# A change to a kernel

A Trainium2 kernel in raw Bass. Each change is traced through the code before it is run; then its result is given, and at the end why.

## The inputs

The reference program's inputs, by name, type and shape:

~~~text
x: float32 [8, 100, 256]
ctx_2048: float32 [8, 1444, 256]
mask_BxSxS2_ff0: float32 [8, 100, 1444]
mask_BxS2_bk0: bool [8, 1444]
L0_xattn_decay: float32 []
L0_xattn_W_in: float32 [256, 256]
L0_xattn_b_in: float32 [256]
L0_xattn_W_out: float32 [256, 256]
L0_xattn_b_out: float32 [256]
L0_xattn_gamma: float32 [256]
L0_xattn_beta: float32 [256]
L0_ffn_gate_weight: float32 [16, 256]
L0_ffn_gate_up_weights: float32 [16, 352, 256]
L0_ffn_down_weights: float32 [16, 256, 176]
L0_ffn_shared_gate_up: float32 [704, 256]
L0_ffn_shared_down: float32 [256, 352]
L1_ffn_gate_weight: float32 [8, 256]
L1_ffn_gate_lora_A: float32 [16, 256]
L1_ffn_gate_lora_B: float32 [8, 16]
L1_ffn_gate_up_proj: float32 [8, 256, 256]
L1_ffn_down_proj: float32 [8, 128, 256]
L1_ffn_gup_lora_A: float32 [8, 16, 256]
L1_ffn_gup_lora_B: float32 [8, 256, 16]
L1_ffn_down_lora_A: float32 [8, 16, 128]
L1_ffn_down_lora_B: float32 [8, 256, 16]
L2_xattn_Wq: float32 [256, 256]
L2_xattn_bq: float32 [256]
L2_xattn_Wk: float32 [256, 256]
L2_xattn_bk: float32 [256]
L2_xattn_Wv: float32 [256, 256]
L2_xattn_bv: float32 [256]
L2_ffn_gate_weight: float32 [32, 256]
L2_ffn_gate_up_proj: float32 [32, 192, 256]
L2_ffn_down_proj: float32 [32, 256, 96]
L2_ffn_similarity: float32 [32, 32]
L3_ffn_Wr: float32 [32, 256]
L3_ffn_U: float32 [32, 256, 16]
L3_ffn_V: float32 [32, 16, 256]
L3_ffn_attr: float32 [32, 32]
L3_ffn_Wa: float32 [1, 32]
~~~

## The kernel

This version passes the check below. Parts that the changes do not touch are left out, as marked.

~~~python
from contextlib import ExitStack
import numpy as np
import concourse.bass as bass
from concourse import mybir
F32 = mybir.dt.float32
BF16 = mybir.dt.bfloat16
U32 = mybir.dt.uint32
U8 = mybir.dt.uint8
ACT = mybir.ActivationFunctionType
ALU = mybir.AluOpType
AX = mybir.AxisListType
B, Q, D, T = 8, 100, 256, 1444
TOK = B * Q
DM = D // 128
HT = TOK // 2
PAST = T - Q
HEADS, HD = 16, 16
SETS, GRP, PAD = 4, 4, 32
VW = HD + 1
LN_EPS = 1e-5
FAR = -1.0e30
FULL = PAST // 128
NCH = 12
CA = (T - FULL * 128) // 2
CB = (PAST - FULL * 128, Q)
AW = T // 3 + 1
# ... lines 27 to 29 left out
        self.name, self.E, self.K, self.C, self.shared, self.gated = name, experts, top, chunks, shared, gated
        self.rep = 128 // experts
        self.cols = DM * (2 if gated else 1) * 128
FFN0 = Ffn("l0", 16, 4, 25, shared=3)
FFN1 = Ffn("l1", 8, 2, 8)
# ... lines 35 to 39 left out
def xn_count(name, b=B):
    return NORMS.index(name) * B + b
# ... lines 42 to 45 left out
def w_count(r):
    return ROUTERS.index(r) * 2 + 2
class Chain:
    def __init__(self, eng, sem):
        self.eng, self.sem, self.n, self.base = eng, sem, 0, 0
    def add(self, ins):
        ins.then_inc(self.sem, 1)
        self.n += 1
    def wait(self):
        self.eng.wait_ge(self.sem, self.base + self.n)
    def link(self, ins):
        self.add(ins)
        self.wait()
    def enter(self, i, first, per):
        self.base = (i - first) * per
        self.n0 = self.n
# ... lines 62 to 65 left out
def build(nc, d, out):
    ctx = ExitStack()
    with ctx:
        def sb(name, shape, dt=F32):
            return ctx.enter_context(nc.sbuf_tensor("sb_" + name, shape, dt))
        sems = {}
        def sem(name):
            if name not in sems:
                sems[name] = ctx.enter_context(nc.semaphore(name))
            return sems[name]
        x = sb("x", [Q, B, D])
        xn = sb("xn", [Q, B, D])
        xnT = sb("xnT", [128, DM, TOK])
        yT = sb("yT", [128, DM, TOK])
        ident = sb("ident", [128, 128])
        flip = sb("flip", [128, 128])
        identb = sb("identb", [Q, Q], BF16)
# ... lines 83 to 88 left out
        rstd = sb("rstd", [Q, B])
        wgu = [sb(f"wgu{i}", [128, FFN0.cols]) for i in range(2)]
# ... lines 91 to 146 stand in the diff
        first = ar(6440, B * 16, Q).rearrange("p (b j i) -> p b j i", b=B, j=4)
# ... lines 148 to 150 left out
        moved = ar(6700, B * 4, Q).rearrange("p (b j) -> p b j", b=B)
# ... lines 152 to 165 stand in the diff
        vn2 = [ar(5776 + 3072 * i, 3072).rearrange("p (c d) -> p c d", c=NCH) for i in range(2)]
        bias = [ar(11920 + T * i, T, Q) for i in range(2)]
# ... lines 168 to 178 left out
        ssum = ar(26772, 1, Q)
# ... lines 180 to 185 stand in the diff
                sp.dma_start(dst, src, **kw).then_inc(sem(name), 16)
            load("in_x", x[:, :, :], d["x"].rearrange("b q d -> q b d"))
# ... lines 188 to 194 stand in the diff
            load("in_l0w", bout_b, d["b_out"].partition_broadcast(Q))
            load("in_l0w", gam_b, d["gamma"].partition_broadcast(Q))
# ... lines 197 to 209 stand in the diff
            load("in_lora", bdn, d["dnB"])
            load("in_lora", glA, d["glA"])
# ... lines 212 to 215 left out
            sp.wait_ge(sem("zeroed"), 4)
            for e in range(8):
                s = slice(16 * e, 16 * e + 16)
                load("in_blk", bblk[s, :, :].rearrange("p c (g n) -> p c g n", g=2)[:, :, :, s],
                     d["gupB"][e].rearrange("r c g f -> r c g f"))
# ... lines 221 to 229 stand in the diff
                        k = c % 2
                    if not isinstance(c, int) or c >= 2:
                        sp.wait_ge(sem(f.name + "_gu_done"), 2 * c - 2)
                    sp.dma_start(wgu[k][:, 0:f.cols], gu(c)).then_inc(sem(f"{f.name}_wgu{k}"), 16)
                    if not isinstance(c, int) or c >= 2:
                        sp.wait_ge(sem(f.name + "_down_done"), 2 * c - 2)
                    sp.dma_start(wd[k][:, :], dn(c)).then_inc(sem(f"{f.name}_wd{k}"), 16)
                head = 3 if f.C % 2 else 2
                for c in range(head):
                    chunk(c, None)
                if f.C - head > 2:
                    with sp.Fori(0, (f.C - head) // 2) as i:
                        c = i * 2 + head
                        chunk(c, head % 2)
                        chunk(c + 1, (head + 1) % 2)
                else:
                    for c in range(head, f.C):
                        chunk(c, None)
            def dram_chunks(name):
# ... lines 249 to 274 stand in the diff
                    .then_inc(sem(f"{name}_in{k}"), 16)
                sp.dma_start(vn2[k][:, 0:FULL, :], d["ctx"][bass.ds(b, 1), 0:FULL * 128, :]
                             .rearrange("a (c p) d -> p (a c) d", p=128)).then_inc(sem(f"{name}_in{k}"), 16)
                at = FULL * 128
# ... lines 279 to 288 left out
            sp.wait_ge(sem("w_ready"), w_count("l1r"))
# ... lines 290 to 297 left out
            sp.wait_ge(sem("w_ready"), w_count("l2r"))
# ... lines 299 to 309 left out
        def _(pool):
            ch = Chain(pool, sem("pool_own"))
            def wait_register(name, value):
                pool.wait_ge(sem(name), value)
                pool.sem_inc(sem("pool_turns"), 1)
            pool.memset(mhalf[:, :], -0.5).then_inc(sem("mhalf_set"), 1)
            pool.memset(bblk[:, :, :], 0.0).then_inc(sem("zeroed"), 1)
# ... lines 317 to 324 stand in the diff
            pool.affine_select(out=farb[:, :], in_=farb[:, :], pattern=[[-1, Q]], compare_op=ALU.is_ge, fill=FAR,
                               base=0, channel_multiplier=1).then_inc(sem("far_ready"), 1)
            def norm(name):
                pool.wait_ge(sem("stat"), NORMS.index(name) + 1)
                ch.link(pool.tensor_scalar(rstd[:, :], mv[:, :, 1], LN_EPS, None, ALU.add))
# ... lines 330 to 355 stand in the diff
                    wait_register("l1_out", b + 1)
                n = 128 if c < FULL else CA
                pool.tensor_copy(vaug[k][0:n, c, :, 0:HD], vnat[0:n, c, :].rearrange("p (h v) -> p h v", h=HEADS))\
                    .then_inc(sem("l1_vaug"), 1)
                if c == NCH - 1:
                    pool.wait_ge(sem("l1_vaug"), b * NCH + NCH)
                    pool.sem_inc(sem("l1_vfree"), 1)
            def masks(b, nk):
                for h in range(HEADS):
                    wait_register("l1_exp", (b * HEADS + h) * 4 + 8)
                    tail = pr[h % 2][0:CA, FULL:NCH, :]
                    pool.affine_select(out=tail, in_=tail, pattern=[[-CA, 2], [1, Q]], compare_op=ALU.is_ge, fill=0.0,
# ... lines 368 to 378 stand in the diff
                masks(b, 1)
# ... lines 380 to 401 left out
        @block.scalar
# ... lines 403 to 409 stand in the diff
                for j in range(2):
# ... lines 411 to 420 left out
                        .then_inc(sem("w_ready"), 1)
            def ffn(f):
# ... lines 423 to 425 left out
                if f.gated:
                    head = 3 if f.C % 2 else 2
# ... lines 428 to 433 left out
                for m in range(DM):
                    act.wait_ge(sem(f.name + "_down_done"), 2 * f.C)
# ... lines 436 to 479 stand in the diff
            transposed("n5")
            def single(name):
                act.sem_inc(sem(name + "_pt"), 3)
                def body(b, k):
                    act.wait_ge(sem(name + "_max"), b + 1)
                    act.activation(pb[k], sc, ACT.Exp, bias=nmx, accum_out=ssum).then_inc(sem(name + "_exp"), 1)
# ... lines 486 to 512 left out
        @block.tensor
# ... lines 514 to 531 stand in the diff
                if c >= 2:
                    pe.wait_ge(sem("merged"), 2 * (c - 1))
# ... lines 534 to 537 left out
                last.then_inc(sem("lora"), 1)
# ... lines 539 to 559 stand in the diff
                for m in range(DM):
# ... lines 561 to 564 left out
                    pe.wait_ge(sem("xn"), xn_count(name, b + 1))
# ... lines 566 to 589 left out
            def ffn(f):
                nm = f.name
                def gu(c, k, hf):
# ... lines 593 to 597 left out
                    for w in range(2 if f.gated else 1):
                        for m in range(DM):
                            at = (m * 2 + w) * 128 if f.gated else m * 128
# ... lines 601 to 618 left out
                head = 3 if f.C % 2 else 2
                for c in range(head):
                    chunk(c, c % 2, c - 1 if c else None, (c - 1) % 2, c == 1)
                if f.C - head > 2:
                    with pe.Fori(0, (f.C - head) // 2) as i:
                        k0 = head % 2
                        c = i * 2 + head
                        n0 = i + (head // 2 + 1)
# ... lines 627 to 633 left out
                for b in range(B):
# ... lines 635 to 637 left out
                    if b % 2:
                        last.then_inc(sem(nm + "_back"), 1)
            transposes("n2")
            router("n2", "l0", FFN0, 0)
# ... lines 642 to 715 stand in the diff
            ffn(FFN1)
# ... lines 717 to 734 left out
            def single(name, new):
# ... lines 736 to 748 left out
                def values(b, k):
                    pe.wait_ge(sem(name + "_p"), b + 1)
                    at = 0
# ... lines 752 to 783 left out
            pe.wait_ge(sem("w_ready"), w_count("l2r"))
# ... lines 785 to 790 left out
            pe.wait_ge(sem("w_ready"), w_count("l3r"))
# ... lines 792 to 796 left out
        def _(dve):
            ch = Chain(dve, sem("dve_own"))
# ... lines 799 to 817 stand in the diff
            for c in range(FFN1.C):
                dve.wait_ge(sem("lora"), c + 1)
                k = 2 + 2 * (c % 2)
                dve.scalar_tensor_tensor(mgu[:, c, :], ps[:, k, :], 2.0, mgu[:, c, :], ALU.mult, ALU.add).then_inc(sem("merged"), 1)
                dve.scalar_tensor_tensor(mdn[:, c, :], ps[:, k + 1, 0:D], 2.0, mdn[:, c, :], ALU.mult, ALU.add).then_inc(sem("merged"), 1)
# ... lines 823 to 843 left out
            def norm(name, src=x):
                stats(name, src)
                for b in range(B):
                    dve.tensor_scalar(xn[:, b, :], src[:, b, :], mv[:, b, 0:1], rstd[:, b:b + 1], ALU.subtract, ALU.mult)\
# ... lines 848 to 860 stand in the diff
            dve.wait_ge(sem("xn"), xn_count("n0"))
            for j in range(4):
                add(dve.tensor_tensor(xn[:, 2 * j:2 * j + 2, :], xn[:, 2 * j:2 * j + 2, :], ps[0:Q, j, :].rearrange("q (b d) -> q b d", b=2), ALU.add))
            ch.wait()
            link(dve.tensor_tensor(xn[:, :, :], xn[:, :, :], bc(bout_b.unsqueeze(1), [Q, B, D]), ALU.add))
            norm("n1", xn)
            dve.wait_ge(sem("xn"), xn_count("n1"))
# ... lines 868 to 870 left out
            def router(r, f):
# ... lines 872 to 882 left out
                src = v3(rl) if r == "l3r" else v3(rp)
# ... lines 884 to 941 left out
                dve.wait_ge(sem("w_ready"), w_count(r))
# ... lines 943 to 948 left out
            def ffn(f):
                nm = f.name
# ... lines 951 to 962 left out
                head = 3 if f.C % 2 else 2
                if f.C - head <= 2:
                    head = f.C
# ... lines 966 to 977 left out
                for j in range(4):
# ... lines 979 to 983 left out
                    else:
# ... lines 985 to 1023 stand in the diff
            norm("n4")
# ... lines 1025 to 1099 left out
        per, f = 128 // experts, f2 // 2
# ... lines 1101 to 1116 left out
    ctx = a["ctx_2048"]
# ... lines 1118 to 1148 left out
~~~

## The check

Each version is built for the chip and then run in the instruction-level simulator with its race detector on. The run must end, and the outputs must be finite and agree with the reference within bounds. A version can fail by a data race, a semaphore race, a deadlock, NaN or inf, wrong values, a read of memory that it has not written, or a refusal by the build. The simulator fills memory that was never written with NaN and refuses most reads of bytes that still belong to an earlier tile. The race detector takes semaphore waits and drains, with what follows from them, as order. Queue order serves between TensorE's matmuls and transposes, except in the row-tile case below; on another engine it does not order a compute instruction's write after an earlier compute instruction's read, whatever the distance. It also counts as data races, when nothing orders them, two engines on one PSUM bank and 32-partition quadrant, reads included; two matmuls from different row tiles of one tiling mode into one bank and quadrant; and two Pool instructions in which different Q7 cores both read or both write the same 16 partitions, the cores being counted from each operand's start partition. A wait on an engine's compute instruction covers its earlier compute instructions. Most reads of SBUF or PSUM bytes last written under another tensor's name are refused, padding included.

## Change 1, to the kernel above

~~~diff
--- before.py
+++ after.py
@@ -91,56 +91,59 @@
         wd = [sb(f"wd{i}", [128, D]) for i in range(2)]
         sg = [sb(f"sg{i}", [128, HT]) for i in range(2)]
         hb = [sb(f"hb{i}", [128, HT]) for i in range(2)]
-        mgu = sb("mgu", [128, FFN1.C, FFN1.cols])
-        mdn = sb("mdn", [128, FFN1.C, D])
         gate = {0: sb("gate0", [128, DM, 16]), 1: sb("gate1", [128, DM, 8]),
                 2: sb("gate2", [128, DM, 32]), 3: sb("gate3", [128, DM, 32])}
         awcol = sb("awcol", [128, 1])
         awmat = sb("awmat", [128, 128])
         simb = sb("simb", [128, 128])
-        arena = sb("arena", [128, 29400])
+        arena = sb("arena", [128, 38912])
+        parts = nc.dram_tensor("parts", (3, B, D, T), BF16).ap()
+        merged_gu = nc.dram_tensor("merged_gu", (FFN1.C, 128, FFN1.cols), F32).ap()
+        merged_dn = nc.dram_tensor("merged_dn", (FFN1.C, 128, D), F32).ap()
         def ar(at, n, p=128):
             return arena[0:p, at:at + n]
         ps = ctx.enter_context(nc.psum_tensor("ps", [128, 8, 512], F32))
-        nat = [ar(3072 * i, 3072).rearrange("p (c d) -> p c d", c=NCH) for i in range(3)]
-        crow = ar(9300, T, 1)
-        krow = ar(10800, T, 1)
-        orow = ar(12300, T, 1)
-        ccol = ar(13800, NCH)
-        dk = ar(13846, 2, 1)
-        cflip = ar(13820, NCH)
-        csum = ar(13840, 2)
-        wkv = ar(13850, DM * B).rearrange("p (m b) -> p m b", m=DM)
-        s1 = ar(13870, DM * B).rearrange("p (m b) -> p m b", m=DM)
-        s1r = ar(13900, DM * B * Q).rearrange("p (m b q) -> p m b q", m=DM, b=B)
-        winT = ar(15600, DM * D).rearrange("p (m e) -> p m e", m=DM)
-        woutT = ar(16200, DM * D).rearrange("p (m e) -> p m e", m=DM)
-        bin_c = ar(16800, DM)
-        bout_b = ar(16810, D, Q)
-        gam_b = ar(17070, D, Q)
-        bet_b = ar(17330, D, Q)
-        ones1 = ar(17600, 128)
-        agup = ar(17800, D)
-        bblk = ar(18060, 2048).rearrange("p (c n) -> p c n", c=FFN1.C)
-        adn = ar(20110, 1024).rearrange("p (c n) -> p c n", c=FFN1.C)
-        bdn = ar(21140, D)
-        glA = ar(21400, D, 16)
-        glB = ar(21660, 8, 16)
-        sim1 = ar(21700, 32, 32)
-        attr_r = ar(21740, 32)
-        wa_b = ar(21780, 32)
-        aw_t = ar(21820, 32)
-        rl = ar(22000, B * 32, Q)
-        rp = ar(22260, B * 32, Q)
-        rmx = ar(22520, B, Q)
-        rsum = ar(22530, B, Q)
-        v8 = ar(22540, B * 8, Q).rearrange("p (b k) -> p b k", b=B)
-        i8 = ar(22610, B * 8, Q).bitcast(U32).rearrange("p (b k) -> p b k", b=B)
-        if8 = ar(22680, B * 8, Q).rearrange("p (b k) -> p b k", b=B)
-        rw = ar(22750, B * 32, Q)
-        rsel = ar(23010, B * 32, Q)
-        wrep = ar(23270, B * 128, Q).rearrange("p (b n) -> p b n", b=B)
-        rtmp = ar(24300, B * 128, Q)
+        ct = [ar(1444 * i, T) for i in range(3)]
+        part = [ar(4332 + 2166 * i, 2166).bitcast(BF16).rearrange("p (t k) -> p t k", t=3) for i in range(3)]
+        rest = [ar(10830 + 1444 * i, T) for i in range(2)]
+        crow = ar(13718, T)
+        krow = ar(15162, T)
+        orow = ar(16606, T)
+        prod = ar(18050, T)
+        dk = ar(19850, 2)
+        csum = ar(19840, 2)
+        wkv = ar(19850, DM * B).rearrange("p (m b) -> p m b", m=DM)
+        s1 = ar(19870, DM * B).rearrange("p (m b) -> p m b", m=DM)
+        s1r = ar(19900, DM * B * Q).rearrange("p (m b q) -> p m b q", m=DM, b=B)
+        winT = ar(21600, DM * D).rearrange("p (m e) -> p m e", m=DM)
+        woutT = ar(22200, DM * D).rearrange("p (m e) -> p m e", m=DM)
+        bin_c = ar(22800, DM)
+        bout_b = ar(22810, D, Q)
+        gam_b = ar(23070, D, Q)
+        bet_b = ar(23330, D, Q)
+        ones1 = ar(23600, 128)
+        agup = ar(23800, D)
+        bblk = ar(24060, 2048).rearrange("p (c n) -> p c n", c=FFN1.C)
+        adn = ar(26110, 1024).rearrange("p (c n) -> p c n", c=FFN1.C)
+        bdn = ar(27140, D)
+        glA = ar(27400, D, 16)
+        glB = ar(27660, 8, 16)
+        sim1 = ar(27700, 32, 32)
+        attr_r = ar(27740, 32)
+        wa_b = ar(27780, 32)
+        aw_t = ar(27820, 32)
+        mgu = ar(31000, FFN1.C * FFN1.cols).rearrange("p (c n) -> p c n", c=FFN1.C)
+        mdn = ar(31000 + FFN1.C * FFN1.cols, FFN1.C * D).rearrange("p (c n) -> p c n", c=FFN1.C)
+        rl = ar(28000, B * 32, Q)
+        rp = ar(28260, B * 32, Q)
+        rmx = ar(28520, B, Q)
+        rsum = ar(28530, B, Q)
+        v8 = ar(28540, B * 8, Q).rearrange("p (b k) -> p b k", b=B)
+        i8 = ar(28610, B * 8, Q).bitcast(U32).rearrange("p (b k) -> p b k", b=B)
+        if8 = ar(28680, B * 8, Q).rearrange("p (b k) -> p b k", b=B)
+        rw = ar(28750, B * 32, Q)
+        rsel = ar(29010, B * 32, Q)
+        wrep = ar(29270, B * 128, Q).rearrange("p (b n) -> p b n", b=B)
         oh = ar(0, B * 8 * 32, Q)
         cand = ar(2100, B * 16 * 32, Q)
         pick = ar(6300, B * 16, Q).rearrange("p (b j i) -> p b j i", b=B, j=4)
@@ -152,14 +155,15 @@
         w8 = ar(6740, B * 8, Q).rearrange("p (b k) -> p b k", b=B)
         secT = ar(6810, TOK)
         scand = ar(7700, B * 128, Q)
-        kpad = [ar(5776 * i, 5776).rearrange("p (s k) -> p s k", s=SETS) for i in range(2)]
-        khi = [ar(11552 + 2888 * i, 2888).bitcast(BF16).rearrange("p (s k) -> p s k", s=SETS) for i in range(2)]
-        vnat = ar(17328, 3072).rearrange("p (c d) -> p c d", c=NCH)
-        vaug = [ar(20400 + 3264 * i, 3264).rearrange("p (c h v) -> p c h v", c=NCH, h=HEADS) for i in range(2)]
-        pr = [ar(26928 + 1200 * i, 1200).rearrange("p (c q) -> p c q", c=NCH) for i in range(2)]
-        xq = [sb(f"xq{i}", [Q, SETS, GRP, PAD]) for i in range(2)]
-        qa = [sb(f"qa{i}", [128, SETS, Q], BF16) for i in range(2)]
-        qb = [sb(f"qb{i}", [128, SETS, Q]) for i in range(2)]
+        kstk = [ar(11552 * i, 11552).bitcast(BF16).rearrange("p (h k) -> p h k", h=HEADS) for i in range(2)]
+        vnat = ar(23104, 3072).rearrange("p (c d) -> p c d", c=NCH)
+        vaug = [ar(26176 + 3264 * i, 3264).rearrange("p (c h v) -> p c h v", c=NCH, h=HEADS) for i in range(2)]
+        pr = [ar(32704 + 1200 * i, 1200).rearrange("p (c q) -> p c q", c=NCH) for i in range(2)]
+        qs = [ar(35104 + 800 * i, 800).bitcast(BF16).rearrange("p (h q) -> p h q", h=HEADS) for i in range(2)]
+        xs = [ar(36704 + 768 * i, 768, Q).bitcast(BF16).rearrange("p (h t r) -> p h t r", h=HEADS, t=6) for i in range(2)]
+        xr = ar(38240, D, Q).rearrange("p (h r) -> p h r", h=HEADS)
+        nm = [ar(38496 + 8 * i, 8, Q).bitcast(BF16) for i in range(2)]
+        ot = ar(38512, SETS * Q)
         den = sb("den", [Q, HEADS])
         att = sb("att", [Q, HEADS, HD])
         ctT = [ar(2888 * i, 2888).rearrange("p (m k) -> p m k", m=DM) for i in range(2)]
@@ -180,6 +184,19 @@
         rsm = ar(26774, 1, Q)
         anym = [ar(26776 + 2 * i, 1, Q) for i in range(2)]
         block = ctx.enter_context(nc.Block())
+        def v_load(eng, b):
+            eng.dma_start(vnat[:, 0:FULL, :], d["ctx"][bass.ds(b, 1), 0:FULL * 128, :]
+                          .rearrange("a (c p) d -> p (a c) d", p=128)).then_inc(sem("in_vnat"), 16)
+            eng.dma_start(vnat[0:CA, FULL:NCH, :], d["ctx"][bass.ds(b, 1), FULL * 128:T, :]
+                          .rearrange("a (c p) d -> p (a c) d", p=CA)).then_inc(sem("in_vnat"), 16)
+        def stack_loads(eng, b, k, s):
+            h = slice(GRP * s, GRP * s + GRP)
+            at = 0
+            for n in (3, 2, 1):
+                for t in range(n):
+                    src = parts[t, bass.ds(b, 1), GRP * HD * s:GRP * HD * (s + 1), :].rearrange("a (h r) k -> (a r) h k", r=HD)
+                    eng.dma_start(kstk[k][at:at + HD, h, :], src).then_inc(sem(f"in_stk{k}{s}"), 16)
+                    at += HD
         @block.sync
         def _(sp):
             def load(name, dst, src, **kw):
@@ -188,7 +205,7 @@
             load("in_const", ident[:, :], d["ident"])
             load("in_const", flip[:, :], d["flip"])
             load("in_const", iota[:, :], d["iota"].partition_broadcast(Q))
-            load("in_decay", dk[0:1, 0:1], d["decay"])
+            load("in_decay", dk[:, 0:1], d["decay"].partition_broadcast(128))
             load("in_l0w", winT, d["winT"].rearrange("(m p) e -> p m e", p=128))
             load("in_l0w", woutT, d["woutT"].rearrange("(m p) e -> p m e", p=128))
             load("in_l0w", bin_c, d["b_in"])
@@ -197,13 +214,10 @@
             load("in_l0w", bet_b, d["beta"].partition_broadcast(Q))
             for n in range(4):
                 load("in_gate", gate[n][:, :, :], d[f"gate{n}T"].rearrange("(m p) e -> p m e", p=128))
-            def nat_load(b):
-                head = T - 11 * 128
-                sp.dma_start(nat[b % 3][:, 0:11, :], d["ctx"][b, head:T, :].rearrange("(c p) d -> p c d", p=128))\
-                    .then_inc(sem(f"in_nat{b % 3}"), 16)
-                sp.dma_start(nat[b % 3][0:head, 11, :], d["ctx"][b, 0:head, :]).then_inc(sem(f"in_nat{b % 3}"), 16)
-            for b in range(3):
-                nat_load(b)
+            def ct_load(u):
+                sp.dma_start(ct[u % 3], d["ctxT"][u // DM, (u % DM) * 128:(u % DM) * 128 + 128, :]).then_inc(sem(f"in_ct{u % 3}"), 16)
+            for u in range(3):
+                ct_load(u)
             load("in_lora", mgu[:, :, :], d["l1_gu"].rearrange("c p n -> p c n"))
             load("in_lora", mdn[:, :, :], d["l1_dn"].rearrange("c p n -> p c n"))
             load("in_lora", agup, d["gupA"])
@@ -221,9 +235,16 @@
                 load("in_blk", adn[s, :, s], d["dnA"][e])
             for j in range(4):
                 load("in_blk", simb[32 * j:32 * j + 32, 32 * j:32 * j + 32], d["sim"])
-            for b in range(3, B):
-                sp.wait_ge(sem("nat_used"), b - 2)
-                nat_load(b)
+            for u in range(DM * B):
+                sp.wait_ge(sem("kl_done"), u + 1)
+                sp.dma_start(parts[:, u // DM, (u % DM) * 128:(u % DM) * 128 + 128, :].rearrange("t p k -> p t k"), part[u % 3])\
+                    .then_inc(sem(f"parts_out{u % 3}"), 16)
+                if u + 3 < DM * B:
+                    sp.wait_ge(sem("rest_done"), u + 1)
+                    ct_load(u + 3)
+            sp.wait_ge(sem("merged"), 2 * FFN1.C)
+            sp.dma_start(merged_gu.rearrange("c p n -> p c n"), mgu).then_inc(sem("merged_out"), 16)
+            sp.dma_start(merged_dn.rearrange("c p n -> p c n"), mdn).then_inc(sem("merged_out"), 16)
             def ffn_loads(f, gu, dn):
                 def chunk(c, k):
                     if k is None:
@@ -249,26 +270,21 @@
                 return (lambda c: d[name + "_gu"][bass.ds(c, 1), :, :].rearrange("a p n -> p (a n)"),
                         lambda c: d[name + "_dn"][bass.ds(c, 1), :, :].rearrange("a p n -> p (a n)"))
             ffn_loads(FFN0, *dram_chunks("l0"))
-            sp.wait_ge(sem("w_ready"), w_count("l0"))
-            sp.wait_ge(sem("pad_ones"), 2)
-            def l1_loads(b, k):
-                sp.wait_ge(sem("l1_out"), b + 1)
-                for g in range(GRP):
-                    sp.dma_start(kpad[k][32 * g:32 * g + HD, :, :],
-                                 d["ctxT"][bass.ds(b, 1), :, :].rearrange("a (s g r) k -> g (a r) s k", s=SETS, g=GRP)[g])\
-                        .then_inc(sem(f"in_kpad{k}"), 16)
-                sp.wait_ge(sem("l1_vfree"), b + 1)
-                sp.dma_start(vnat[:, 0:FULL, :], d["ctx"][bass.ds(b, 1), 0:FULL * 128, :]
-                             .rearrange("a (c p) d -> p (a c) d", p=128)).then_inc(sem("in_vnat"), 16)
-                sp.dma_start(vnat[0:CA, FULL:NCH, :], d["ctx"][bass.ds(b, 1), FULL * 128:T, :]
-                             .rearrange("a (c p) d -> p (a c) d", p=CA)).then_inc(sem("in_vnat"), 16)
-            with sp.Fori(0, B // 2) as i:
-                b = i * 2
-                l1_loads(b, 0)
-                l1_loads(b + 1, 1)
-            sp.wait_ge(sem("merged"), 2 * FFN1.C)
-            ffn_loads(FFN1, lambda c: mgu[:, bass.ds(c, 1), :].rearrange("p a n -> p (a n)"),
-                      lambda c: mdn[:, bass.ds(c, 1), :].rearrange("p a n -> p (a n)"))
+            sp.wait_ge(sem("l1_vfree"), 1)
+            v_load(sp, 1)
+            with sp.Fori(0, (B - 2) // 2) as i:
+                for k in range(2):
+                    b = i * 2 + (k + 2)
+                    sp.wait_ge(sem("l1_vfree"), b)
+                    sp.sem_inc(sem("sp_turns"), 1)
+                    v_load(sp, b)
+                    for s in range(SETS):
+                        sp.wait_ge(sem("l1_sc"), b * (3 * HEADS) + 3 * GRP * (s + 1))
+                        sp.sem_inc(sem("sp_turns"), 1)
+                        stack_loads(sp, b, k, s)
+            sp.wait_ge(sem("merged_out"), 32)
+            ffn_loads(FFN1, lambda c: merged_gu[bass.ds(c, 1), :, :].rearrange("a p n -> p (a n)"),
+                      lambda c: merged_dn[bass.ds(c, 1), :, :].rearrange("a p n -> p (a n)"))
             def single_loads(name, b, k, masked):
                 sp.wait_ge(sem(name + "_o"), b + 1)
                 sp.dma_start(ctT[k][:, :, :], d["ctxT"][bass.ds(b, 1), :, :].rearrange("a (m p) k -> p (a m) k", p=128))\
@@ -317,8 +333,7 @@
             pool.memset(adn[:, :, :], 0.0).then_inc(sem("zeroed"), 1)
             pool.memset(simb[:, :], 0.0).then_inc(sem("zeroed"), 1)
             pool.memset(ones1, 1.0).then_inc(sem("zeroed"), 1)
-            for k in range(2):
-                pool.memset(xq[k][:, :, :, :], 0.0).then_inc(sem("xq_zero"), 1)
+            pool.memset(ot, 0.0).then_inc(sem("zeroed"), 1)
             pool.wait_ge(sem("in_const"), 48)
             ch.link(pool.tensor_copy(identb[:, :], ident[0:Q, 0:Q]))
             ch.link(pool.memset(farb[:, :], 0.0))
@@ -330,26 +345,18 @@
                 pool.tensor_tensor(rstd[:, :], rstd[:, :], mhalf[:, :], ALU.pow).then_inc(sem("rstd"), 1)
                 pool.wait_ge(sem("rstd"), NORMS.index(name) + 1)
             pool.wait_ge(sem("mhalf_set"), 1)
-            norm("n0")
-            norm("n1")
-            norm("n2")
-            norm("n3")
-            pool.wait_ge(sem("w_ready"), w_count("l0"))
-            for k in range(2):
-                for g in range(GRP):
-                    ch.link(pool.memset(kpad[k][32 * g:32 * g + VW, :, :], 1.0))
-                pool.memset(vaug[k][:, :, :, HD], 1.0).then_inc(sem("pad_ones"), 1)
-            pool.wait_ge(sem("pad_ones"), 2)
-            pool.wait_ge(sem("xn"), xn_count("n3"))
-            pool.wait_ge(sem("xq_zero"), 2)
             def prepare_queries(b, k):
-                pool.wait_ge(sem("l1_q"), b * 2 + 1)
-                for g in range(GRP):
-                    pool.dma_start(khi[k][32 * g:32 * g + HD, :, :],
-                                   d["ctxT"][bass.ds(b, 1), :, :].rearrange("a (s g r) k -> g (a r) s k", s=SETS, g=GRP)[g])\
-                        .then_inc(sem(f"in_khi{k}"), 16)
-                pool.tensor_copy(xq[k][:, :, :, 0:HD], xn[:, bass.ds(b, 1), :]
-                                 .rearrange("q a (s g r) -> q (a s) g r", s=SETS, g=GRP)).then_inc(sem("l1_xq"), 1)
+                pool.wait_ge(sem("l1_q"), b * 6 + 3)
+                src = xn[:, bass.ds(b, 1), :].rearrange("q a (h r) -> q (a h) r", h=HEADS)
+                at = 0 if isinstance(b, int) else b
+                pool.tensor_copy(xs[k][:, :, 0:3, :], src.unsqueeze(2).broadcast_to([Q, HEADS, 3, HD])).then_inc(sem("l1_xs"), 1)
+                wait_register("l1_xs", b * 4 + 1)
+                pool.tensor_tensor(xr, src, xs[k][:, :, 0, :], ALU.subtract).then_inc(sem("l1_xs"), 1)
+                wait_register("l1_xs", b * 4 + 2)
+                pool.tensor_copy(xs[k][:, :, 3:5, :], xr.unsqueeze(2).broadcast_to([Q, HEADS, 2, HD])).then_inc(sem("l1_xs"), 1)
+                wait_register("l1_xs", b * 4 + 3)
+                pool.tensor_tensor(xs[k][:, :, 5, :], xr, xs[k][:, :, 3, :], ALU.subtract).then_inc(sem("l1_xs"), 1)
+                wait_register("l1_xs", b * 4 + 4)
             def copy_values(b, k, c):
                 if c == 0:
                     wait_register("in_vnat", b * 32 + 32)
@@ -368,11 +375,29 @@
                                        base=PAST - FULL * 128, channel_multiplier=-1).then_inc(sem("l1_masked"), 1)
                     if nk is not None and h < NCH:
                         copy_values(b + 1, nk, h)
-            pool.sem_inc(sem("l1_vfree"), 1)
+            for u in range(DM * B):
+                pool.wait_ge(sem("km_done"), u + 1)
+                pool.tensor_tensor(part[u % 3][:, 2, :], rest[u % 2], part[u % 3][:, 1, :], ALU.subtract).then_inc(sem("kl_done"), 1)
+            norm("n0")
+            norm("n1")
+            norm("n2")
+            pool.wait_ge(sem("w_ready"), w_count("l0"))
+            for n in range(3):
+                pool.wait_ge(sem(f"parts_out{n}"), 16 * ((DM * B + 2 - n) // 3))
+            pool.wait_ge(sem("merged_out"), 32)
+            for k in range(2):
+                pool.memset(kstk[k][96:97, :, :], 1.0).then_inc(sem("stack_ones"), 1)
+                pool.wait_ge(sem("stack_ones"), k + 1)
+            for k in range(2):
+                pool.memset(vaug[k][:, :, :, HD], 1.0).then_inc(sem("value_ones"), 1)
+                pool.wait_ge(sem("value_ones"), k + 1)
+            pool.wait_ge(sem("in_vnat"), 32)
+            for c in range(NCH):
+                copy_values(0, 0, c)
+            norm("n3")
+            pool.wait_ge(sem("xn"), xn_count("n3"))
             prepare_queries(0, 0)
             prepare_queries(1, 1)
-            for c in range(NCH):
-                copy_values(0, 0, c)
             with pool.Fori(0, (B - 2) // 2) as i:
                 b = i * 2
                 prepare_queries(b + 2, 0)
@@ -403,7 +428,18 @@
         def _(act):
             ch = Chain(act, sem("act_own"))
             act.wait_ge(sem("in_decay"), 16)
-            act.activation(dk[0:1, 1:2], dk[0:1, 0:1], ACT.Sigmoid).then_inc(sem("decayed"), 1)
+            act.activation(dk[:, 1:2], dk[:, 0:1], ACT.Sigmoid).then_inc(sem("decayed"), 1)
+            act.sem_inc(sem("l1_exp"), 4)
+            act.sem_inc(sem("l1_q"), 13)
+            for u in range(DM * B + 1):
+                if u < DM * B:
+                    act.wait_ge(sem(f"in_ct{u % 3}"), 16 * (u // 3 + 1))
+                    if u >= 3:
+                        act.wait_ge(sem(f"parts_out{u % 3}"), 16 * (u // 3))
+                    act.activation(part[u % 3][:, 0, :], ct[u % 3], ACT.Copy).then_inc(sem("kh_done"), 1)
+                if u:
+                    act.wait_ge(sem("rest_done"), u)
+                    act.activation(part[(u - 1) % 3][:, 1, :], rest[(u - 1) % 2], ACT.Copy).then_inc(sem("km_done"), 1)
             act.wait_ge(sem("aw_dot"), 1)
             act.activation(awcol[:, :], aw_t[:, 0:1], ACT.Sigmoid).then_inc(sem("aw_sig"), 1)
             def transposed(name, dst=xnT):
@@ -436,44 +472,54 @@
                     act.activation(yT[:, m, 0:HT], ps[:, 4 + 2 * m, 0:HT], ACT.Copy).then_inc(sem(f.name + "_yT"), 1)
             transposed("n2")
             router("l0", FFN0)
+            act.wait_ge(sem("w_ready"), w_count("l0"))
+            for n in range(3):
+                act.wait_ge(sem(f"parts_out{n}"), 16 * ((DM * B + 2 - n) // 3))
+            act.wait_ge(sem("merged_out"), 32)
+            v_load(act, 0)
+            for k in range(2):
+                for s in range(SETS):
+                    stack_loads(act, k, k, s)
             ffn(FFN0)
-            def l1_queries(b, k, dst, name):
-                act.wait_ge(sem("l1_" + name + "_tr"), b + 1)
-                act.activation(dst[k][:, :, :], ps[:, 7, 0:SETS * Q].rearrange("p (s q) -> p s q", s=SETS), ACT.Copy)\
-                    .then_inc(sem("l1_q"), 1)
-            def l1_exps(b):
+            def query_copies(b, k):
+                for n in range(2):
+                    act.wait_ge(sem("l1_qtr"), b * 2 + (n + 1))
+                    act.activation(qs[k][0:96, 8 * n:8 * n + 8, :],
+                                   ps[0:96, 7, :].bitcast(BF16)[:, 0:8 * Q].rearrange("p (h q) -> p h q", h=8), ACT.Copy)\
+                        .then_inc(sem("l1_q"), 1)
+            def max_copy(b, k, s):
+                act.wait_ge(sem("l1_mtr"), b * SETS + (s + 1))
+                act.activation(qs[k][96:97, GRP * s:GRP * s + GRP, :],
+                               ps[96:97, 7, 0:GRP * Q].rearrange("p (h q) -> p h q", h=GRP), ACT.Copy).then_inc(sem("l1_q"), 1)
+            def exps(b, h):
+                n = b * HEADS + h
+                act.wait_ge(sem("l1_pv"), n + 1)
+                for j in range(3):
+                    act.wait_ge(sem("l1_sc"), n * 3 + (j + 1 + 6 * HEADS))
+                    for c0, c1, rows in (((0, 4, 128),), ((4, 8, 128),), ((8, 10, 128), (10, 12, CA)))[j]:
+                        act.activation(pr[h % 2][0:rows, c0:c1, :],
+                                       ps[0:rows, 3 + j, (c0 - 4 * j) * Q:(c1 - 4 * j) * Q].rearrange("p (c q) -> p c q", q=Q),
+                                       ACT.Exp, scale=HD ** -0.5).then_inc(sem("l1_exp"), 1)
+            def batch(b, k, ahead):
+                if ahead:
+                    query_copies(b + 1, 1 - k)
                 for h in range(HEADS):
-                    n = b * HEADS + h
-                    act.wait_ge(sem("l1_pv"), n + 1)
-                    for j in range(3):
-                        act.wait_ge(sem("l1_sc"), n * 3 + (j + 1))
-                        if j < 2:
-                            act.activation(pr[h % 2][:, 4 * j:4 * j + 4, :],
-                                           ps[:, 3 + j, 0:4 * Q].rearrange("p (c q) -> p c q", c=4), ACT.Exp, scale=HD ** -0.5)\
-                                .then_inc(sem("l1_exp"), 1)
-                        else:
-                            act.activation(pr[h % 2][:, 8:10, :],
-                                           ps[:, 5, 0:2 * Q].rearrange("p (c q) -> p c q", c=2), ACT.Exp, scale=HD ** -0.5)\
-                                .then_inc(sem("l1_exp"), 1)
-                            act.activation(pr[h % 2][0:CA, 10:12, :],
-                                           ps[0:CA, 5, 2 * Q:4 * Q].rearrange("p (c q) -> p c q", c=2), ACT.Exp, scale=HD ** -0.5)\
-                                .then_inc(sem("l1_exp"), 1)
-            act.sem_inc(sem("l1_exp"), 4)
-            act.sem_inc(sem("l1_q"), 3)
-            l1_queries(0, 0, qa, "qa")
-            l1_queries(0, 0, qb, "qb")
+                    if ahead and h and h % GRP == 0:
+                        max_copy(b + 1, 1 - k, h // GRP - 1)
+                    exps(b, h)
+                act.wait_ge(sem("l1_pv"), b * HEADS + (HEADS + 2))
+                for g in range(GRP):
+                    act.activation(ot[32 * g:32 * g + VW, :], ps[32 * g:32 * g + VW, 6, 0:SETS * Q], ACT.Copy).then_inc(sem("l1_ot"), 1)
+                if ahead:
+                    max_copy(b + 1, 1 - k, SETS - 1)
+            query_copies(0, 0)
+            for s in range(SETS):
+                max_copy(0, 0, s)
             with act.Fori(0, (B - 2) // 2) as i:
-                b = i * 2
-                l1_queries(b + 1, 1, qa, "qa")
-                l1_exps(b)
-                l1_queries(b + 1, 1, qb, "qb")
-                l1_queries(b + 2, 0, qa, "qa")
-                l1_exps(b + 1)
-                l1_queries(b + 2, 0, qb, "qb")
-            l1_queries(B - 1, 1, qa, "qa")
-            l1_exps(B - 2)
-            l1_queries(B - 1, 1, qb, "qb")
-            l1_exps(B - 1)
+                batch(i * 2, 0, True)
+                batch(i * 2 + 1, 1, True)
+            batch(B - 2, 0, True)
+            batch(B - 1, 1, False)
             transposed("n4")
             router("l1r", FFN1)
             ffn(FFN1)
@@ -514,18 +560,8 @@
         def _(pe):
             def mm(o, l, r, start, stop, **kw):
                 return pe.matmul(o, l, r, start=start, stop=stop, **kw)
-            pe.wait_ge(sem("c_row"), 1)
-            pe.wait_ge(sem("zeroed"), 4)
-            for c in range(NCH):
-                n = 128 if c < 11 else T - 11 * 128
-                at = 10 - c if c < 11 else c
-                last = mm(ps[0:n, 0, at:at + 1], crow[0:1, c * 128:c * 128 + n], ones1[0:1, 0:1], True, True)
-            last.then_inc(sem("c_col"), 1)
+            pe.wait_ge(sem("zeroed"), 5)
             pe.wait_ge(sem("in_const"), 48)
-            pe.wait_ge(sem("c_col_sb"), 2)
-            n = T - 11 * 128
-            mm(ps[:, 1, 0:11], flip[:, :], ccol[:, 0:11], True, True)
-            mm(ps[0:n, 1, 11:12], flip[0:n, 128 - n:128], ccol[0:n, 11:12], True, True).then_inc(sem("c_flip"), 1)
             pe.wait_ge(sem("in_lora"), 9 * 16)
             pe.wait_ge(sem("in_blk"), 20 * 16)
             for c in range(FFN1.C):
@@ -539,21 +575,11 @@
             for m in range(DM):
                 last = mm(ps[:, 6, m * 8:m * 8 + 8], glA[:, m * 128:m * 128 + 128], glB, True, True)
             last.then_inc(sem("lora_gate"), 1)
-            pe.wait_ge(sem("c_ready"), 1)
-            mm(ps[:, 1, 32:33], ones1[:, :], csum[:, 0:1], True, True).then_inc(sem("csum_ready"), 1)
-            for b in range(B):
-                pe.wait_ge(sem(f"in_nat{b % 3}"), 32 * (b // 3 + 1))
-                for m in range(DM):
-                    for c in range(NCH):
-                        n = 128 if c < 11 else T - 11 * 128
-                        last = mm(ps[:, 7, m * B + b:m * B + b + 1], nat[b % 3][0:n, c, m * 128:m * 128 + 128],
-                                  cflip[0:n, c:c + 1], c == 0, c == NCH - 1)
-                last.then_inc(sem("nat_used"), 1)
             pe.wait_ge(sem("wkv_ready"), 1)
             pe.wait_ge(sem("in_l0w"), 96)
             for e in range(DM):
                 for m in range(DM):
-                    last = mm(ps[:, 6, 64 + e * B:64 + e * B + B], winT[:, m, e * 128:e * 128 + 128], wkv[:, m, :], m == 0, m == DM - 1)
+                    last = mm(ps[:, 7, e * B:(e + 1) * B], winT[:, m, e * 128:e * 128 + 128], wkv[:, m, :], m == 0, m == DM - 1)
             last.then_inc(sem("s1_done"), 1)
             pe.wait_ge(sem("s1_ready"), 2)
             for b in range(B):
@@ -642,74 +668,92 @@
             pe.wait_ge(sem("w_ready"), w_count("l0"))
             ffn(FFN0)
             pe.wait_ge(sem("far_ready"), 1)
-            def q_turn(b, k, name):
-                if name == "qa":
-                    pe.wait_ge(sem("l1_xq"), b + 1)
-                else:
-                    pe.wait_ge(sem("l1_amax"), b * HEADS + (HEADS + 1))
-                pe.wait_ge(sem("l1_q"), b * 2 + (3 if name == "qa" else 4))
-                for s in range(SETS):
-                    last = pe.transpose(ps[:, 7, s * Q:(s + 1) * Q], xq[k][:, s, :, :].rearrange("q g r -> q (g r)"), ident[0:Q, 0:Q])
-                last.then_inc(sem(f"l1_{name}_tr"), 1)
+            def query_turns(b, k):
+                pe.wait_ge(sem("l1_xs"), b * 4 + 4)
+                for n in range(2):
+                    pe.wait_ge(sem("l1_q"), b * 6 + (n + 13))
+                    for h in range(8):
+                        last = pe.transpose(ps[0:96, 7, :].bitcast(BF16)[:, h * Q:(h + 1) * Q],
+                                            xs[k][:, 8 * n + h, :, :].rearrange("q t r -> q (t r)"), identb[:, :])
+                    last.then_inc(sem("l1_qtr"), 1)
+            def max_turn(b, k, s):
+                pe.wait_ge(sem("l1_amax"), b * HEADS + (GRP * (s + 1) + 1))
+                pe.wait_ge(sem("l1_q"), b * 6 + (s + 15))
+                for g in range(GRP):
+                    h = GRP * s + g
+                    last = mm(ps[96:97, 7, g * Q:(g + 1) * Q], nm[k][:, h:h + 1], identb[:, :], True, True)
+                last.then_inc(sem("l1_mtr"), 1)
             def a_head(b, k, h):
-                s, g = h // GRP, h % GRP
+                if h % GRP == 0:
+                    s = h // GRP
+                    pe.wait_ge(sem(f"in_stk{k}{s}"), 96 * (b // 2 + 1) if isinstance(b, int) else b[1])
+                b = b if isinstance(b, int) else b[0]
                 pe.wait_ge(sem("l1_amax"), b * HEADS + (h + 1))
                 for j, a in enumerate(A0):
-                    last = mm(ps[0:Q, j, 0:AW], qa[k][32 * g:32 * g + HD, s, :], khi[k][32 * g:32 * g + HD, s, a:a + AW],
-                              True, True)
+                    last = mm(ps[0:Q, j, 0:AW], qs[k][0:96, h, :], kstk[k][0:96, h, a:a + AW], True, True)
                 last = mm(ps[0:Q, 2, AW - Q:AW], identb[:, :], farb[:, :], False, True, skip_group_check=True)
                 last.then_inc(sem("l1_a"), 1)
             def chunk_keys(c):
                 return (c * 128, 128) if c < FULL else (FULL * 128 + CA * (c - FULL), CA)
             def b_scores(b, k, h):
-                s, g = h // GRP, h % GRP
+                if h % GRP == 0:
+                    pe.wait_ge(sem("l1_q"), b * 6 + (h // GRP + 16))
                 for j in range(3):
                     pe.wait_ge(sem("l1_exp"), (b * HEADS + h) * 4 + (1, 2, 4)[j])
                     for c in range(4 * j, 4 * j + 4):
                         at, n = chunk_keys(c)
-                        last = mm(ps[0:n, 3 + j, (c % 4) * Q:(c % 4) * Q + Q], kpad[k][32 * g:32 * g + VW, s, at:at + n],
-                                  qb[k][32 * g:32 * g + VW, s, :], True, True)
+                        last = mm(ps[0:n, 3 + j, (c % 4) * Q:(c % 4) * Q + Q], kstk[k][0:97, h, at:at + n],
+                                  qs[k][0:97, h, :], True, True)
                     last.then_inc(sem("l1_sc"), 1)
             def b_values(b, k, h):
-                n0 = b * HEADS + (h + 1)
-                pe.wait_ge(sem("l1_masked"), n0)
+                s, g = h // GRP, h % GRP
+                pe.wait_ge(sem("l1_masked"), b * HEADS + (h + 1))
                 if h == 0:
                     pe.wait_ge(sem("l1_ofree"), b + 1)
+                    pe.wait_ge(sem("l1_vaug"), b * NCH + NCH)
                 for c in range(NCH):
                     n = 128 if c < FULL else CA
-                    last = mm(ps[0:Q, 6, h * VW:(h + 1) * VW], pr[h % 2][0:n, c, :], vaug[k][0:n, c, h, :], c == 0, c == NCH - 1)
+                    last = mm(ps[32 * g:32 * g + VW, 6, s * Q:(s + 1) * Q], vaug[k][0:n, c, h, :], pr[h % 2][0:n, c, :],
+                              c == 0, c == NCH - 1)
                 last.then_inc(sem("l1_pv"), 1)
-            def b_start(b, k, n):
-                pe.wait_ge(sem("l1_q"), b * 2 + 5)
-                pe.wait_ge(sem(f"in_kpad{k}"), n * 64)
-                pe.wait_ge(sem("l1_vaug"), b * NCH + NCH)
-            def a_start(b, k, n):
-                q_turn(b, k, "qa")
-                pe.wait_ge(sem("l1_q"), b * 2 + 4)
-                pe.wait_ge(sem(f"in_khi{k}"), n * 64)
-            def both(b, k, n, na):
+            def out_turn(b):
+                pe.wait_ge(sem("l1_ot"), b * GRP + GRP)
+                for s in range(SETS):
+                    last = pe.transpose(ps[0:Q, 6, s * 128:(s + 1) * 128], ot[:, s * Q:(s + 1) * Q], ident[:, :])
+                last.then_inc(sem("l1_oT"), 1)
+            def both(b, k, na, before=True):
                 if na is not None:
-                    a_start(b + 1, 1 - k, na)
-                b_start(b, k, n)
+                    query_turns(b + 1, 1 - k)
+                    pe.wait_ge(sem("l1_q"), b * 6 + 21)
                 for h in range(HEADS):
+                    if na is not None and h and h % GRP == 0:
+                        max_turn(b + 1, 1 - k, h // GRP - 1)
                     b_scores(b, k, h)
                     if na is not None:
-                        a_head(b + 1, 1 - k, h)
+                        a_head(b + 1 if isinstance(b, int) else (b + 1, na), 1 - k, h)
+                    if h == 0 and before:
+                        out_turn(b - 1)
                     if h:
                         b_values(b, k, h - 1)
                 b_values(b, k, HEADS - 1)
                 if na is not None:
-                    q_turn(b + 1, 1 - k, "qb")
+                    max_turn(b + 1, 1 - k, SETS - 1)
             pe.sem_inc(sem("l1_pv"), 2)
-            a_start(0, 0, 1)
+            pe.sem_inc(sem("l1_sc"), 6 * HEADS)
+            query_turns(0, 0)
+            pe.wait_ge(sem("l1_q"), 15)
             for h in range(HEADS):
                 a_head(0, 0, h)
-            q_turn(0, 0, "qb")
-            with pe.Fori(0, (B - 2) // 2) as i:
-                both(i * 2, 0, i + 1, i + 1)
-                both(i * 2 + 1, 1, i + 1, i + 2)
-            both(B - 2, 0, B // 2, B // 2)
-            both(B - 1, 1, B // 2, None)
+                if h % GRP == GRP - 1:
+                    max_turn(0, 0, h // GRP)
+            both(0, 0, 1, before=False)
+            both(1, 1, 1)
+            with pe.Fori(1, (B - 2) // 2) as i:
+                both(i * 2, 0, (i + 1) * 96)
+                both(i * 2 + 1, 1, (i + 2) * 96)
+            both(B - 2, 0, 1)
+            both(B - 1, 1, None)
+            out_turn(B - 1)
             transposes("n4")
             router("n4", "l1r", FFN1, 1)
             pe.wait_ge(sem("w_ready"), w_count("l1r"))
@@ -799,19 +843,24 @@
             link, add = ch.link, ch.add
             def bc(ap, shape):
                 return ap.broadcast_to(shape)
+            dve.sem_inc(sem("l1_ofree"), 1)
+            dve.sem_inc(sem("l1_amax"), 1)
+            dve.sem_inc(sem("l1_out"), 2)
             dve.wait_ge(sem("decayed"), 1)
             link(dve.memset(orow, 1.0))
-            add(dve.memset(cflip, 0.0))
-            link(dve.tensor_scalar(krow, orow, dk[0:1, 1:2], None, ALU.mult))
-            dve.tensor_tensor_scan(crow, krow, orow, 0.0, ALU.mult, ALU.add).then_inc(sem("c_row"), 1)
-            dve.wait_ge(sem("c_col"), 1)
-            n = T - 11 * 128
-            dve.tensor_copy(ccol[:, 0:11], ps[:, 0, 0:11]).then_inc(sem("c_col_sb"), 1)
-            dve.tensor_copy(ccol[0:n, 11:12], ps[0:n, 0, 11:12]).then_inc(sem("c_col_sb"), 1)
-            dve.wait_ge(sem("c_flip"), 1)
-            add(dve.tensor_scalar(cflip[:, 0:11], ps[:, 1, 0:11], 1.0 / T, None, ALU.mult))
-            link(dve.tensor_scalar(cflip[0:n, 11:12], ps[0:n, 1, 11:12], 1.0 / T, None, ALU.mult))
-            dve.tensor_reduce(csum[:, 0:1], cflip, AX.X, ALU.add).then_inc(sem("c_ready"), 1)
+            link(dve.tensor_scalar(krow, orow, dk[:, 1:2], None, ALU.mult))
+            link(dve.tensor_tensor_scan(crow[:, ::-1], krow, orow, 0.0, ALU.mult, ALU.add))
+            link(dve.tensor_reduce(csum[:, 0:1], crow, AX.X, ALU.add))
+            for u in range(DM * B):
+                dve.wait_ge(sem(f"in_ct{u % 3}"), 16 * (u // 3 + 1))
+                add(dve.tensor_tensor_reduce(out=prod, in0=ct[u % 3], in1=crow, scale=1.0 / T, scalar=0.0, op0=ALU.mult, op1=ALU.add,
+                                             accum_out=wkv[:, u % DM, u // DM:u // DM + 1]))
+                dve.wait_ge(sem("kh_done"), u + 1)
+                if u >= 2:
+                    dve.wait_ge(sem("kl_done"), u - 1)
+                ch.wait()
+                dve.tensor_tensor(rest[u % 2], ct[u % 3], part[u % 3][:, 0, :], ALU.subtract).then_inc(sem("rest_done"), 1)
+            dve.engine_nop().then_inc(sem("wkv_ready"), 1)
             dve.wait_ge(sem("in_lora"), 9 * 16)
             link(dve.tensor_tensor(aw_t, attr_r, wa_b, ALU.mult))
             dve.tensor_reduce(aw_t[:, 0:1], aw_t, AX.X, ALU.add).then_inc(sem("aw_dot"), 1)
@@ -848,13 +897,10 @@
                         .then_inc(sem("xn"), 1)
             dve.wait_ge(sem("in_x"), 16)
             norm("n0")
-            dve.wait_ge(sem("nat_used"), B)
-            dve.tensor_copy(wkv, ps[:, 7, 0:DM * B].rearrange("p (m b) -> p m b", m=DM)).then_inc(sem("wkv_ready"), 1)
             dve.wait_ge(sem("s1_done"), 1)
-            dve.wait_ge(sem("csum_ready"), 1)
             for m in range(DM):
-                link(dve.tensor_scalar(csum[:, 1:2], ps[:, 1, 32:33], bin_c[:, m:m + 1], None, ALU.mult))
-                link(dve.tensor_scalar(s1[:, m, :], ps[:, 6, 64 + m * B:64 + m * B + B], csum[:, 1:2], None, ALU.add))
+                link(dve.tensor_scalar(csum[:, 1:2], csum[:, 0:1], bin_c[:, m:m + 1], 1.0 / T, ALU.mult, ALU.mult))
+                link(dve.tensor_scalar(s1[:, m, :], ps[:, 7, m * B:(m + 1) * B], csum[:, 1:2], None, ALU.add))
             for m in range(DM):
                 dve.tensor_copy(s1r[:, m, :, :], bc(s1[:, m, :].unsqueeze(2), [128, B, Q])).then_inc(sem("s1_ready"), 1)
             dve.wait_ge(sem("summed"), 1)
@@ -985,39 +1031,34 @@
                         add(ins)
                 ch.wait()
             norm("n2")
+            for n in range(3):
+                dve.wait_ge(sem(f"parts_out{n}"), 16 * ((DM * B + 2 - n) // 3))
             router("l0", FFN0)
             ffn(FFN0)
             norm("n3")
-            def l1_a(b, k):
-                for h in range(HEADS):
-                    s, g = h // GRP, h % GRP
-                    dve.wait_ge(sem("l1_a"), b * HEADS + (h + 1))
-                    if h == 0:
-                        dve.wait_ge(sem("l1_q"), b * 2 + 4)
-                    dve.tensor_reduce(xq[k][:, s, g, HD:HD + 1], ps[0:Q, 0:3, 0:AW], AX.XY, ALU.max, negate=True)\
-                        .then_inc(sem("l1_amax"), 1)
             def l1_o(b):
-                dve.wait_ge(sem("l1_pv"), b * HEADS + (HEADS + 2))
-                o = ps[0:Q, 6, 0:HEADS * VW].rearrange("q (h v) -> q h v", h=HEADS)
+                dve.wait_ge(sem("l1_oT"), b + 1)
+                o = ps[0:Q, 6, :].rearrange("q (h v) -> q h v", h=HEADS)
                 link(dve.reciprocal(den[:, :], o[:, :, HD]))
                 dve.tensor_tensor(att[:, :, :], o[:, :, 0:HD], bc(den[:, :].unsqueeze(2), [Q, HEADS, HD]), ALU.mult)\
                     .then_inc(sem("l1_ofree"), 1)
                 dve.wait_ge(sem("l1_ofree"), b + 2)
                 xb = x[:, bass.ds(b, 1), :].rearrange("q a d -> q (a d)")
                 dve.tensor_tensor(xb, xb, att[:, :, :].rearrange("q h v -> q (h v)"), ALU.add).then_inc(sem("l1_out"), 1)
-            dve.sem_inc(sem("l1_ofree"), 1)
-            dve.sem_inc(sem("l1_amax"), 1)
-            dve.sem_inc(sem("l1_out"), 2)
-            l1_a(0, 0)
-            with dve.Fori(0, (B - 2) // 2) as i:
-                b = i * 2
-                ch.enter(i, 0, 2)
-                l1_a(b + 1, 1)
-                l1_o(b)
-                l1_a(b + 2, 0)
-                l1_o(b + 1)
+            def l1_a(b, k, before=True):
+                for h in range(HEADS):
+                    dve.wait_ge(sem("l1_a"), b * HEADS + (h + 1))
+                    dve.tensor_reduce(nm[k][:, h:h + 1], ps[0:Q, 0:3, 0:AW], AX.XY, ALU.max, negate=True)\
+                        .then_inc(sem("l1_amax"), 1)
+                    if h == 0 and before:
+                        l1_o(b - 2)
+            l1_a(0, 0, before=False)
+            l1_a(1, 1, before=False)
+            with dve.Fori(1, B // 2) as i:
+                ch.enter(i, 1, 2)
+                l1_a(i * 2, 0)
+                l1_a(i * 2 + 1, 1)
                 ch.leave(B // 2 - 1, 2)
-            l1_a(B - 1, 1)
             l1_o(B - 2)
             l1_o(B - 1)
             dve.wait_ge(sem("l1_out"), B + 2)
~~~

### Trace

1. Hunks in order.
- Arena grows to 38912 words. `mgu`/`mdn` move to 31000..37144. DRAM `parts`, `merged_gu`, `merged_dn` are new, as are `ct`, `part`, `rest`, `prod`. `dk` and `wkv` both start at 19850. `rtmp` goes.
- `kstk` (0..23104), `qs`, `xs`, `xr`, `nm`, `ot` (38512..38912) replace `kpad`/`khi`/`xq`/`qa`/`qb`; `vnat`, `vaug`, `pr` move.
- `v_load`, `stack_loads`: six DMAs per `in_stk{k}{s}`.
- SP: broadcast `dk`, `ct_load`, `parts_out`, `merged_out`, new l1 loop.
- Pool: `ot` memset, three-way query split, `kl_done` loop, ones memsets, `copy_values(0,0)` before `norm("n3")`.
- ACT: `kh_done`/`km_done` loop, first loads, `query_copies`, `max_copy`, `ot` copies.
- PE: column and flip matmuls go, s1 moves to bank 7, `query_turns`/`max_turn` use bank 7, values and `out_turn` use bank 6.
- DVE: reversed scan, `tensor_tensor_reduce`, `rest_done`, `l1_o` inside `l1_a`.

2. Space. The arena adds 38048 B per partition. Removed: `mgu` 16384 (its 512 columns match `ps[:, k, :]`), `mdn` 8192, `xq` 4096, `qa` 1600, `qb` 3200. Net +4576 B. Printed tensors total about 201.5 kB against about 208 KiB (212992 B); lines 83 to 88 are left out.

3. Does `wkv` destroy `dk`? `wkv[:,0,0]` is word 19850, written at u=0; ACT's read is behind `decayed`. Word 19851 is written at u=2; its reader is `link(dve.tensor_scalar(krow, ...))`, already waited on. The overlap is ordered.

4. Split pipeline.
- u=0: ACT waits `in_ct0` 16 and writes plane 0. DVE waits `kh_done` 1 and writes `rest[0]`. ACT waits `rest_done` 1, Pool `km_done` 1, SP `kl_done` 1 before storing and reloading `ct[0]`.
- u=3: ACT waits `parts_out0` 16 before rewriting `part[0]`; planes 1 and 2 follow from that wait.
- `rest[u % 2]` is rewritten after `kl_done` u-1, which is trip u-2's Pool read and, through `km_done`, ACT's.
- `prod` rewrites are separated by `ch.wait()`, which also puts the last `wkv` write before the `engine_nop` raising `wkv_ready`.
- Slots receive 6, 5, 5 stores; `(16 + 2 - n) // 3` gives 6, 5, 5.
- 2166 words hold 3×1444 bf16, and `part[2]` ends at 10830 where `rest` begins.

5. Values. The stack rows are planes 0,1,2,0,1,0; `xs` slots are hi,hi,hi,mid,mid,lo, so the six leading products appear. Row 96 is ones times the bf16 negative maximum; that shift is the same for all keys of a query and cancels in `den`. The old `cflip` was the reversed scan over T; `crow[:, ::-1]` with `scale=1.0 / T` gives the same weights, and `csum` takes its 1/T in the `tensor_scalar`. On a reversed scan output or `tensor_tensor_reduce` the Trainium skill does not say.

6. PE waits removed ahead of the s1 matmuls: `c_row`, `c_col_sb`, `c_ready`, `in_nat`. `zeroed` 5 stays and covers `ot`. The s1 matmuls no longer follow DVE's bank 6 reads by way of the old copy, but they now write bank 7, and DVE reads it after `s1_done`. `bin_c` is covered by PE's `in_l0w` wait. SP's `zeroed` 4 counts four Pool memsets that precede the new one.

7. Arena reuse. `kstk` covers `part`, `ct`, router scratch and layer-0 weights; `vaug[1]`, `pr`, `qs`, `xs[0]` cover `mgu`/`mdn`. ACT and Pool both wait `w_ready`, all `parts_out` and `merged_out` 32 first. DVE waits `parts_out` before `router("l0")` writes `oh`. SP reads `parts` after `l1_vfree`, which Pool raises after its own `parts_out` waits. These overwrites now run during `ffn(FFN0)` rather than after n3; whether the router's tail or that FFN reads arena words lies in lines left out, as does any use of `rtmp`.

8. Pool core rule. `memset(kstk[k][96:97])` starts at partition 96, so its core differs from the neighbours'. Before it stands the `rstd` wait of `norm("n2")`; after each stands `stack_ones` k+1. PE sees the ones through `l1_xs`, raised by later Pool instructions.

9. `l1_q` starts at 13, six per batch: query copy n gives 6b+14+n, max copy s gives 6b+16+s.
- `query_turns` waits 6b+13+n: the previous batch's last max copy, then copy 0.
- `both` waits 6b+21, both copies of batch b+1.
- `max_turn` waits 6b+15+s, the last reader of bank 7; `b_scores` waits 6b+16+s.
- `prepare_queries` waits 6b+3: 3 and 9 for batches 0 and 1, 15 for batch 2, 45 for batch 7 (batch 5's copies).
Each bank 7 access and each reuse of `xs[k]` has its wait. The bf16 transposes write runs of 100 at even offsets, 1600 B in all, which meets the aligned-pair condition for 2-byte transposes in the Trainium skill's "PSUM — Partial Sum Buffer".

10. Stacks. `l1_sc` starts at 96. SP's wait for b=2, s=0 is 108, the 12 score groups of batch 0's set 0; for b=7, s=3 it is 384 = 96+6×48, the end of batch 5. That increment also covers the earlier `a_head` reads. `a_head` waits 96 for batches 0 and 1, 192 for batch 2, (i+1)×96 = 192 for batch 3, (i+2)×96 = 288 for batch 4, 384 for batch 7. The next six DMAs on a semaphore issue only after that wait has been passed, so no mixed count arises.

11. Values path. The initial `l1_vfree` increment is gone; `copy_values(0,0,11)` gives 1, which releases `v_load(sp, 1)`. Batch b waits b, raised in `masks(b-2)` at h=11, and PE needs stack b only in `both(b-1)`. `l1_out` 2 is now set at DVE's start, so the early `copy_values(0,0,0)` is not held.

12. Bank 6. Head h=4s+g accumulates in quadrant g, columns 100s; groups run one after another, each with its own start. ACT reads after `l1_pv` 16b+18 and `out_turn` waits `l1_ot` 4b+4. The transposes write all 512 columns of partitions 0..99, rows 17..31 of each group coming from the zeroed `ot`. DVE waits `l1_oT`, reading column 128s+32g+16 as denominator. `b_values(b,0)` waits `l1_ofree` b+1, raised by `l1_o(b-1)` inside `l1_a(b+1)` at h=0, after `out_turn(b-1)` at PE's h=0. No cycle forms; `l1_o(6)` and `l1_o(7)` meet `both(7)` and the final `out_turn`.

13. Loops. PE `Fori(1, 3)` covers batches 2..5. DVE `Fori(1, 4)` makes 3 trips with two links each, matching `enter(i, 1, 2)` and `leave(3, 2)`. The rewrite of `att` follows `link(dve.reciprocal)`, and of `nm[k]` follows `l1_a`, raised after `max_turn` two batches back.

14. Forecast. The printed lines show no unordered access, miscount or cycle. The riskiest new access is the early load of `kstk` and `vnat` over `part`, weights and router scratch, closed by ACT's `w_ready`, `parts_out` and `merged_out` waits. What remains is a build refusal of a new instruction form or a conflict in omitted lines. A pass is expected.

Verdict before the run: it passes the check (chance of passing: 62 in 100).

### Result

The version passed the check.

## Why change 1 passed

A near version failed with a data race:

~~~text
PsumBankConflict: PSUM bank conflict (core 0): PE WRITE(ps) and the earlier PE WRITE(ps) both use PSUM bank 6, partitions 0-31, and nothing orders them: the earlier instruction is PE instruction #1011 and engine PE is only synchronized with PE instructions through #994. PSUM collision: two Tensor Engine matmuls from different row tiles (stationary operands at SBUF partitions 0 and 32, tiling mode 32x128) write the same PSUM bank quadrant (partitions 0-99 and 0-99) without ordering. The PE array runs different row tiles of one tiling mode concurrently; on trn2 this is NRT error 1004 (PSUM_COLLISION) at 4 or more fp32 columns per matmul and silently wrong sums at 1-2 columns.
[cut]
~~~

From that version to this one:

~~~diff
--- before.py
+++ after.py
@@ -334,4 +334,5 @@
             pool.memset(simb[:, :], 0.0).then_inc(sem("zeroed"), 1)
             pool.memset(ones1, 1.0).then_inc(sem("zeroed"), 1)
+            pool.memset(ot, 0.0).then_inc(sem("zeroed"), 1)
             pool.wait_ge(sem("in_const"), 48)
             ch.link(pool.tensor_copy(identb[:, :], ident[0:Q, 0:Q]))
@@ -560,5 +561,5 @@
             def mm(o, l, r, start, stop, **kw):
                 return pe.matmul(o, l, r, start=start, stop=stop, **kw)
-            pe.wait_ge(sem("zeroed"), 4)
+            pe.wait_ge(sem("zeroed"), 5)
             pe.wait_ge(sem("in_const"), 48)
             pe.wait_ge(sem("in_lora"), 9 * 16)
@@ -718,9 +719,6 @@
             def out_turn(b):
                 pe.wait_ge(sem("l1_ot"), b * GRP + GRP)
-                pe.sem_inc(sem("pe_turns"), 1)
-                for h in range(HEADS):
-                    s, g = h // GRP, h % GRP
-                    rows = slice(32 * g, 32 * g + VW)
-                    last = pe.transpose(ps[0:Q, 6, h * VW:(h + 1) * VW], ot[rows, s * Q:(s + 1) * Q], ident[rows, 32 * g:32 * g + VW])
+                for s in range(SETS):
+                    last = pe.transpose(ps[0:Q, 6, s * 128:(s + 1) * 128], ot[:, s * Q:(s + 1) * Q], ident[:, :])
                 last.then_inc(sem("l1_oT"), 1)
             def both(b, k, na, before=True):
@@ -1041,5 +1039,5 @@
             def l1_o(b):
                 dve.wait_ge(sem("l1_oT"), b + 1)
-                o = ps[0:Q, 6, 0:HEADS * VW].rearrange("q (h v) -> q h v", h=HEADS)
+                o = ps[0:Q, 6, :].rearrange("q (h v) -> q h v", h=HEADS)
                 link(dve.reciprocal(den[:, :], o[:, :, HD]))
                 dve.tensor_tensor(att[:, :, :], o[:, :, 0:HD], bc(den[:, :].unsqueeze(2), [Q, HEADS, HD]), ALU.mult)\
~~~

The weakest place is the new `out_turn`, which turns the head outputs back to query-major order in PSUM bank 6. The near version issued sixteen transposes of 17-row slices, `ot[rows, s * Q:(s + 1) * Q]` with `rows = slice(32 * g, 32 * g + VW)`, into `ps[0:Q, 6, h * VW:(h + 1) * VW]`. Operands starting at partitions 0, 32, 64 and 96 are different row tiles, all writing partitions 0-99 of bank 6 with only queue order between them. The message names bank 6, stationary operands at partitions 0 and 32 and outputs 0-99, likely heads g=0 and g=1. The rule comes from the message and agrees with the Trainium skill's "PSUM — Partial Sum Buffer": different row tiles must not use one bank at once, and software must synchronise them.

The passing line, `pe.transpose(ps[0:Q, 6, s * 128:(s + 1) * 128], ot[:, s * Q:(s + 1) * Q], ident[:, :])`, reads all 128 partitions from partition 0, so queue order suffices. It also reads rows 17..31 of each group, which ACT never writes; `pool.memset(ot, 0.0)` and PE's `zeroed` wait of 5 cover them. DVE's view `ps[0:Q, 6, :]` gives each head 32 columns, denominator at 128s+32g+16. Behaviour on the chip: not run.

The trace in hindsight. Step 12 decided it: it followed the full 512-column transposes, the zeroed rows of `ot` and the stride of 32. It never asked the row-tile question that broke the near version.

Step 6 is false in "`zeroed` 5 stays": the removed line was `pe.wait_ge(sem("zeroed"), 4)`; the change raises it to 5.

Steps 2 and 7 rested on left-out lines, and step 5 on new instruction forms. The pass settles these for the build and simulator: space, the reversed scan output, `tensor_tensor_reduce`, early arena overwrites, and the removal of `rtmp`.

To carry over. When a change adds or reshapes TensorE transposes or matmuls that share a PSUM bank and quadrant, list each stationary operand's start partition: in one tiling mode, slices starting at 0, 32, 64 or 96 are different row tiles, and queue order does not separate them. A full 128-partition operand avoids this, provided every row it reads has been written.
